# A change to a kernel

A Trainium2 kernel in raw Bass. Each change is traced through the code before it is run; then its result is given, and at the end why.

## The inputs

From the reference program:

~~~python
kernel_name = 'mk_adj_preln_d2_adj_512_f775d3'
~~~

The reference program's inputs, by name, type and shape:

~~~text
x: float32 [4096, 512]
adj: int32 [4096, 4096]
L0_gnn_W: float32 [512, 512]
L0_gnn_a_src: float32 [8, 64]
L0_gnn_a_dst: float32 [8, 64]
L1_gnn_W_self: float32 [512, 512]
L1_gnn_b_self: float32 [512]
L1_gnn_W_nb: float32 [512, 512]
L1_gnn_b_nb: float32 [512]
L1_gnn_W_comb: float32 [1024, 512]
L1_gnn_b_comb: float32 [512]
~~~

## The kernel

This version passes the check below. Parts that the changes do not touch are left out, as marked.

~~~python
import concourse.bass as bass
from concourse import mybir
from contextlib import ExitStack
F32 = mybir.dt.float32
BF16 = mybir.dt.bfloat16
FP16 = mybir.dt.float16
I32 = mybir.dt.int32
ALU = mybir.AluOpType
ACT = mybir.ActivationFunctionType
AX = mybir.AxisListType
RMAX = bass.bass_isa.ReduceOp.max
P = 128
F = 512
FC = F // P
H = 8
D = F // H
DE = D + 1
PP, PM = 3, 2
VP, VALW = PP * DE, (PP + PM) * DE
GSCALE = 2.0 ** 4
MSCALE = 2.0 ** 8
SLOPE = 0.2
EPS = 1e-5
BIG = float(2 ** 60)
IB = 1024
KB = IB // P
IB1 = 512
G = 2
LG = 4
RS, RM = 8, 4
BANKS = 8
def build(nc, x, adj, W, a_src, a_dst, W_self, b_self, W_nb, b_nb, W_comb, b_comb, out):
    N = x.shape[0]
    NT = N // P
    NB = N // IB
    NB1 = N // IB1
    NG = NT // G
    NL = NT // LG
    JQ = N // 4
    TQ = JQ // P
    TI = IB1 // P
    CB = TQ * TI * P // 1024
    def dram(name, shape, dt):
        return nc.dram_tensor(name, shape, dt, kind="Internal").ap()
    maskT = dram("maskT_dram", (N, N), BF16)
    diag_raw = dram("diag_dram", (P, NT, P), BF16)
    s_rows = dram("s_rows_dram", (NB, H, IB), F32)
    vals = dram("vals_dram", (H, P, NT, VALW), BF16)
    attn = dram("attn_dram", (NB, H, P, KB * D), F32)
    x1_self = dram("x1_self_dram", (NT, P, 2, F), F32)
    w1_dram = dram("w1_dram", (P, 2 * FC * F + F), F32)
    whole = ExitStack()
    with whole:
        def sem(name):
            return whole.enter_context(nc.semaphore(name))
        def sb(ctx, name, shape, dt):
            return ctx.enter_context(nc.sbuf_tensor(name, shape, dt))
        PS = whole.enter_context(nc.psum_tensor("PS", [P, BANKS, 512], F32))
# ... lines 59 to 62 left out
        d_s = sb(whole, "d_s", [P, NT, 2 * H], F32)
        deg = sb(whole, "deg", [P, NT], F32)
        rdeg = sb(whole, "rdeg", [P, NT], F32)
        a_i = sb(whole, "a_i", [P, H, NT], F32)
        c_i = sb(whole, "c_i", [P, H, NT], F32)
        bias_j = sb(whole, "bias_j", [P, NB, H, NT], F32)
        front = ExitStack()
        XH = sb(front, "XH", [P, NT, F], F32)
        with ExitStack() as ctx:
            Wl = sb(ctx, "Wl", [P, FC, F], F32)
            WT = sb(ctx, "WT", [P, FC, F], F32)
            Wa = sb(ctx, "Wa", [P, FC, 2 * H], F32)
            a_blk = sb(ctx, "a_blk", [P, FC, 2 * H], F32)
            rstd = sb(ctx, "rstd", [P, NT], F32)
# ... lines 77 to 91 left out
            XP = 4
# ... lines 93 to 109 left out
                def _(sp):
                    sp.dma_start(Wl[:], W.rearrange("(c p) f -> p c f", p=P)).then_inc(w_in, 16)
                    n = NT // XP
                    for i in range(XP):
                        sp.dma_start(XH[:, i * n:(i + 1) * n, :],
                                     x[i * n * P:(i + 1) * n * P, :].rearrange("(t p) f -> p t f", p=P)).then_inc(x_in[i], 16)
                    for half in range(2):
                        sp.wait_ge(dg_cast, half)
                        sp.dma_start(dg_in[:], diagonal(adj, half * (NT // 2), NT // 2)).then_inc(dg_ld, 16)
                    with sp.Fori(0, NB1) as b:
                        for q in range(4):
                            sp.wait_ge(mask_ready, b * 4 + q + 1)
                            sp.dma_start(adj_in[:, q % 2],
                                         adj[bass.ds(b * IB1, IB1), q * JQ:(q + 1) * JQ].rearrange("(t p) c -> p t c", p=P)
                                         ).then_inc(adj_ld[q % 2], 16)
                @block.gpsimd
                def _(pool):
                    nc.gpsimd.memset(a_blk[:], 0.0).then_inc(a_cleared, 1)
                    nc.gpsimd.memset(identf[:], 0.0).then_inc(ident_set, 1)
                    nc.gpsimd.memset(identb[:], 0.0).then_inc(ident_set, 1)
                    pool.wait_ge(ident_set, 2)
                    for m in (identf, identb):
                        nc.gpsimd.affine_select(out=m[:], in_=m[:], compare_op=ALU.not_equal, fill=1.0, base=0,
                                                pattern=[[-1, P]], channel_multiplier=1).then_inc(ident_set, 1)
                    pool.wait_ge(dg_copied, 2)
                    pool.dma_start(diag_raw, dg_T[:]).then_inc(dg_out, 16)
                    for i in range(2):
                        pool.wait_ge(stage_out[i], 16 * 2 * NB1 + 16)
                    pool.dma_start(diagonal(maskT, 0, NT), dg_0[:]).then_inc(dg_out, 16)
                    pool.wait_ge(dg_out, 32)
# ... lines 140 to 293 left out
                            for k in range(FC):
                                nc.tensor.matmul(PS[:, B_H, :], h0T[:, q % 2, k, :], WT[:, k, :], start=k == 0, stop=k == FC - 1)
                            for k in range(FC):
                                last = nc.tensor.matmul(PS[:, B_DS, 0:2 * H], h0T[:, q % 2, k, :], Wa[:, k, :],
                                                        start=k == 0, stop=k == FC - 1)
                            last.then_inc(h_ps, 1)
        with ExitStack() as ctx:
            bp = sb(ctx, "bp", [P, H, NT], F32)
            bm = sb(ctx, "bm", [P, H, NT], F32)
            dc = sb(ctx, "dc", [P, H, NT], F32)
            t_i = sb(ctx, "t_i", [P, H, NT], F32)
            lk = sb(ctx, "lk", [P, H, NT], F32)
            dmax = sb(ctx, "dmax", [P, H], F32)
            dall = sb(ctx, "dall", [P, H], F32)
            s_T = sb(ctx, "s_T", [NT, H, P], F32)
            val = sb(ctx, "val", [P, 2, 2, NT, DE], F32)
            parts = sb(ctx, "parts", [P, 2, NT, VALW], BF16)
            Wp = sb(ctx, "Wp", [P, FC, F], F32)
            WpT = sb(ctx, "WpT", [P, FC, F], F32)
            Wc = sb(ctx, "Wc", [P, FC, F], F32)
            fused = sb(ctx, "fused", [P, 2 * FC + 1, F], F32)
            bcol = sb(ctx, "bcol", [P, 2 * FC], F32)
            bwide = sb(ctx, "bwide", [P, 2 * FC, P], F32)
            bc_row = sb(ctx, "bc_row", [P, F], F32)
            dmax_ready, dall_ready, small, exp_done, sT_ps, sT_ready, s_out = (
                sem(n) for n in ("dmax_ready", "dall_ready", "small", "exp_done", "sT_ps", "sT_ready", "s_out"))
            val_ready, hi_ready, rest_ready, mid_ready, minus_ready, plus_ready = (
                sem(n) for n in ("val_ready", "hi_ready", "rest_ready", "mid_ready", "minus_ready", "plus_ready"))
            parts_out = [sem(f"parts_out{i}") for i in range(2)]
            b_in, wide, fused_ps, fused_copied, fused_out = (sem(n) for n in ("b_in", "wide", "fused_ps", "fused_copied", "fused_out"))
            wp_in = [sem(f"wp_in{i}") for i in range(2)]
            wc_in = [sem(f"wc_in{i}") for i in range(2)]
            B_W, B_BIAS = 2, 7
            d_v = d_s[:, :, 0:H].rearrange("p t h -> p h t")
            s_v = d_s[:, :, H:2 * H].rearrange("p t h -> p h t")
            dall_b = dall[:].unsqueeze(2).to_broadcast([P, H, NT])
# ... lines 330 to 332 left out
            with nc.Block() as block:
                @block.sync
                def _(sp):
                    for e in range(2):
                        sp.sem_inc(parts_out[e], 16)
                    sp.dma_start(Wp[:], W_self.rearrange("(c p) f -> p c f", p=P)).then_inc(wp_in[0], 16)
                    sp.dma_start(Wc[:], W_comb[0:F, :].rearrange("(c p) f -> p c f", p=P)).then_inc(wc_in[0], 16)
                    sp.wait_ge(sT_ready, 1)
                    for b in range(NB):
                        sp.dma_start(s_rows[b].rearrange("h (k p) -> k h p", p=P), s_T[b * KB:(b + 1) * KB]).then_inc(s_out, 16)
                    for h in range(H):
                        if h == 1:
                            sp.wait_ge(fused_ps, 1)
                            sp.dma_start(Wp[:], W_nb.rearrange("(c p) f -> p c f", p=P)).then_inc(wp_in[1], 16)
                        if h == 3:
                            sp.wait_ge(fused_ps, 2)
                            sp.dma_start(Wc[:], W_comb[F:2 * F, :].rearrange("(c p) f -> p c f", p=P)).then_inc(wc_in[1], 16)
                        sp.wait_ge(minus_ready, h + 1)
                        sp.wait_ge(plus_ready, h + 3)
                        sp.dma_start(vals[h], parts[:, h % 2]).then_inc(parts_out[h % 2], 16)
                    sp.wait_ge(wide, 2)
                    sp.dma_start(w1_dram, fused[:].rearrange("p k f -> p (k f)")).then_inc(fused_out, 16)
                    for e in range(2):
                        sp.wait_ge(parts_out[e], 16 + 16 * (H // 2))
                    sp.wait_ge(s_out, 16 * NB)
                    sp.wait_ge(fused_out, 16)
                @block.gpsimd
                def _(pool):
                    with nc.allow_non_contiguous_dma(reason="bias columns"):
                        pool.dma_start(bcol[:, 0:FC], b_self.rearrange("(c p) -> p c", p=P)).then_inc(b_in, 16)
                        pool.dma_start(bcol[:, FC:], b_nb.rearrange("(c p) -> p c", p=P)).then_inc(b_in, 16)
                    pool.dma_start(bc_row[:], b_comb.rearrange("(o f) -> o f", o=1).to_broadcast([P, F])).then_inc(b_in, 16)
                    pool.wait_ge(dmax_ready, 1)
                    nc.gpsimd.partition_all_reduce(dall[:], dmax[:], P, RMAX).then_inc(dall_ready, 1)
                    pool.wait_ge(b_in, 48)
                    nc.gpsimd.tensor_copy(bwide[:], bcol[:].unsqueeze(2).to_broadcast([P, 2 * FC, P])).then_inc(wide, 1)
                    pool.sem_inc(plus_ready, 2)
                    with pool.Fori(0, H // 2) as hp:
                        for e in range(2):
                            pool.wait_ge(mid_ready, hp * 2 + e + 1)
                            nc.gpsimd.tensor_tensor(part(e, 2), val[:, e, 0], part(e, 1), ALU.subtract).then_inc(plus_ready, 1)
                @block.tensor
                def _(pe):
                    for h in range(H):
                        last = nc.tensor.transpose(PS[0:NT, h // 4, (h % 4) * P:(h % 4 + 1) * P], d_s[:, :, H + h], identf[:])
                    last.then_inc(sT_ps, 1)
                    for i in range(2):
                        pe.wait_ge(wp_in[i], 16)
                        if i:
                            pe.wait_ge(fused_copied, 2)
                        for k in range(FC):
                            for c in range(FC):
                                last = nc.tensor.transpose(PS[:, B_W + k, c * P:(c + 1) * P], Wp[:, c, k * P:(k + 1) * P], identf[:])
                        last.then_inc(fused_ps, 1)
                        pe.wait_ge(wc_in[i], 16)
                        pe.wait_ge(wide, 1)
                        for c in range(FC):
                            nc.tensor.matmul(PS[:, B_BIAS, :], bwide[:, i * FC + c, :], Wc[:, c, :],
                                             start=i == 0 and c == 0, stop=i == 1 and c == FC - 1)
                        pe.wait_ge(fused_copied, 2 * i + 1)
                        for k in range(FC):
                            for c in range(FC):
                                last = nc.tensor.matmul(PS[:, B_W + k, :], WpT[:, c, k * P:(k + 1) * P], Wc[:, c, :],
                                                        start=c == 0, stop=c == FC - 1)
                        last.then_inc(fused_ps, 1)
# ... lines 398 to 445 left out
                def _(act):
                    def copied(dst, b0, banks, done):
                        act.wait_ge(fused_ps, done)
                        nc.scalar.activation(dst, PS[:, b0:b0 + banks, :], ACT.Copy).then_inc(fused_copied, 1)
                    act.wait_ge(small, 1)
                    nc.scalar.activation(bp[:], dc[:], ACT.Exp).then_inc(exp_done, 1)
                    nc.scalar.activation(bm[:], dc[:], ACT.Exp, scale=SLOPE).then_inc(exp_done, 1)
                    act.wait_ge(small, 5)
                    nc.scalar.activation(a_i[:], a_i[:], ACT.Exp).then_inc(exp_done, 1)
                    nc.scalar.activation(c_i[:], c_i[:], ACT.Exp).then_inc(exp_done, 1)
                    for hp in range(H // 2):
                        def hi(e, s):
                            act.wait_ge(val_ready, hp * 4 + e * 2 + s + 1)
                            nc.scalar.activation(part(e, s * PP), val[:, e, s], ACT.Copy).then_inc(hi_ready, 1)
                        def mid(e):
                            act.wait_ge(rest_ready, hp * 2 + e + 1)
                            nc.scalar.activation(part(e, 1), val[:, e, 0], ACT.Copy).then_inc(mid_ready, 1)
                        act.wait_ge(parts_out[0], (hp + 1) * 16)
                        hi(0, 0)
                        hi(0, 1)
                        mid(0)
                        act.wait_ge(parts_out[1], (hp + 1) * 16)
                        hi(1, 0)
                        hi(1, 1)
                        mid(1)
                        i = hp // 2
                        if hp % 2 == 0:
                            copied(WpT[:], B_W, FC, 2 * i + 1)
                        else:
                            copied(fused[:, i * FC:(i + 1) * FC, :], B_W, FC, 2 * i + 2)
                    copied(fused[:, 2 * FC, :].unsqueeze(1), B_BIAS, 1, 4)
        front.close()
        R = NB * H
        with ExitStack() as ctx:
            mt = sb(ctx, "mt", [P, NT, IB], BF16)
            vt = sb(ctx, "vt", [P, NT, VALW], BF16)
            srow = sb(ctx, "srow", [P, 2, IB], F32)
            stp = sb(ctx, "stp", [P, RS, G, IB], BF16)
            mp = sb(ctx, "mp", [P, RM, G, IB], BF16)
            mm = sb(ctx, "mm", [P, RM, G, IB], BF16)
            acc = sb(ctx, "acc", [P, KB, PP + PM, DE], F32)
            whole_s = sb(ctx, "whole_s", [P, KB, 2, DE], F32)
            joined = sb(ctx, "joined", [P, KB, DE], F32)
            rden = sb(ctx, "rden", [P, KB], F32)
            minus1 = sb(ctx, "minus1", [P, KB], F32)
            o_sb = sb(ctx, "o_sb", [P, KB, D], F32)
            mt_ld = [sem(f"mt_ld{i}") for i in range(2)]
            vt_ld = [sem(f"vt_ld{i}") for i in range(2)]
            srow_ld, srow_used, step_ready, mp_ready, mm_ready, bank_done, acc_ready, acc_free, join, o_out, set_up = (
                sem(n) for n in ("srow_ld", "srow_used", "step_ready", "mp_ready", "mm_ready", "bank_done",
                                 "acc_ready", "acc_free", "join", "o_out", "set_up"))
            ROUND = NG * KB
            JOIN = 7
            bias_f = bias_j[:].rearrange("p b h t -> p (b h t)")
            with nc.Block() as block:
                @block.sync
                def _(sp):
                    def load_srow(b, h):
                        r = b * H + h
                        sp.wait_ge(srow_ld, (r + 1) * 16)
                        sp.wait_ge(srow_used, r + 1)
                        sp.dma_start(srow[:, bass.ds(r % 2, 1)].rearrange("p o i -> p (o i)"),
                                     s_rows[bass.ds(b, 1), bass.ds(h, 1)].rearrange("o q i -> (o q) i").to_broadcast([P, IB])
                                     ).then_inc(srow_ld, 16)
                    def load_groups(b, h, with_mask):
                        r = b * H + h
                        for l in range(NL):
                            js = slice(l * LG, (l + 1) * LG)
                            sp.wait_ge(bank_done, r * ROUND + (l + 1) * (LG // G) * KB)
                            sp.wait_ge(vt_ld[l % 2], (r * (NL // 2) + l // 2 + 1) * 16)
                            sp.dma_start(vt[:, js, :], vals[bass.ds(h, 1), :, js, :].rearrange("o p t c -> (o p) t c")
                                         ).then_inc(vt_ld[l % 2], 16)
                            if with_mask:
                                sp.wait_ge(mt_ld[l % 2], (b * (NL // 2) + l // 2 + 1) * 16)
                                sp.dma_start(mt[:, js, :], maskT[l * LG * P:(l + 1) * LG * P, bass.ds(b * IB, IB)]
                                             .rearrange("(t p) i -> p t i", p=P)).then_inc(mt_ld[l % 2], 16)
                    for ld in (srow_ld, *vt_ld, *mt_ld):
                        sp.sem_inc(ld, 16)
                    with sp.Fori(0, NB) as b:
                        load_srow(b, 0)
                        load_groups(b, 0, True)
                        with sp.Fori(1, H) as h:
                            load_srow(b, h)
                            load_groups(b, h, False)
                @block.scalar
                def _(act):
                    act.sem_inc(srow_used, 2)
                    act.sem_inc(acc_ready, KB)
                    def steps(r, c):
                        for u in range(RS):
                            act.wait_ge(mp_ready, r * NG + c * RS + u + 1)
                            for j in range(G):
                                last = nc.scalar.activation(stp[:, u, j, :], srow[:, bass.ds(r % 2, 1)].rearrange("p o i -> p (o i)"),
                                                            ACT.Relu, bias=bias_f[:, bass.ds(r * NT + c * (RS * G) + u * G + j, 1)])
                            last.then_inc(step_ready, 1)
                    def copy_out(r):
                        act.wait_ge(acc_free, r + 1)
                        for k in range(KB):
                            act.wait_ge(bank_done, (r + 2) * ROUND - KB + k + 1)
                            nc.scalar.activation(acc[:, k].rearrange("p q c -> p (q c)"), PS[:, k, 0:VALW],
                                                 ACT.Copy).then_inc(acc_ready, 1)
                    def store(r):
                        act.wait_ge(join, (r + 1) * JOIN)
                        act.dma_start(attn.rearrange("b h p c -> (b h) p c")[bass.ds(r, 1)].rearrange("o p c -> (o p) c"),
                                      o_sb[:].rearrange("p k c -> p (k c)")).then_inc(o_out, 16)
                    act.sem_inc(o_out, 16)
                    act.wait_ge(srow_ld, 32)
                    steps(0, 0)
                    with act.Fori(1, NG // RS) as c:
                        steps(0, c)
                    with act.Fori(1, R) as r:
                        act.wait_ge(srow_ld, (r + 2) * 16)
                        steps(r, 0)
                        act.wait_ge(step_ready, r * NG)
                        act.sem_inc(srow_used, 1)
                        copy_out(r - 1)
                        with act.Fori(1, NG // RS) as c:
                            steps(r, c)
                        store(r - 1)
                    copy_out(R - 1)
                    store(R - 1)
                    act.wait_ge(o_out, (R + 1) * 16)
                @block.vector
                def _(dve):
                    dve.sem_inc(mp_ready, RS)
                    with dve.Fori(0, NB) as b:
                        with dve.Fori(0, H) as h:
                            with dve.Fori(0, NG // RS) as c:
                                def group(u):
                                    return (b * H + h) * NG + c * RS + u, mt[:, bass.ds(c * (RS * G) + u * G, G), :]
                                def plus(u):
                                    n, m_ = group(u)
                                    l = u * G // LG
                                    dve.wait_ge(step_ready, n + 1)
                                    dve.wait_ge(mt_ld[l % 2], (b * (NL // 2) + c * (RS * G // LG // 2) + l // 2 + 2) * 16)
                                    dve.wait_ge(bank_done, ROUND - (RM - 1) * KB + n * KB)
                                    nc.vector.tensor_tensor(mp[:, u % RM], stp[:, u], m_, ALU.min).then_inc(mp_ready, 1)
                                def minus(u):
                                    n, m_ = group(u)
                                    dve.wait_ge(mp_ready, n + RS + 1)
                                    nc.vector.tensor_tensor(mm[:, u % RM], m_, mp[:, u % RM], ALU.subtract).then_inc(mm_ready, 1)
                                for u in range(0, RS, 2):
                                    plus(u)
                                    plus(u + 1)
                                    minus(u)
                                    minus(u + 1)
# ... lines 592 to 616 left out
                def _(pool):
                    nc.gpsimd.memset(minus1[:], -1.0).then_inc(set_up, 1)
                    pool.wait_ge(set_up, 1)
                    pool.sem_inc(acc_free, 1)
# ... lines 621 to 637 left out
                            pool.wait_ge(o_out, (r + 1) * 16)
                            step(7, nc.gpsimd.tensor_tensor(o_sb[:], joined[:, :, 0:D], rden[:].unsqueeze(2).to_broadcast([P, KB, D]),
                                                            ALU.mult))
        layer1 = ExitStack()
        gh = sb(layer1, "gh", [P, NT, F], FP16)
        gl = sb(layer1, "gl", [P, NT, F], FP16)
        m1a = sb(layer1, "m1a", [P, NT, IB1], BF16)
        m1_ld = [whole.enter_context(nc.semaphore(f"m1_ld{i}")) for i in range(2)]
        m1_dg = [whole.enter_context(nc.semaphore(f"m1_dg{i}")) for i in range(2)]
        def load_mask(sp, m1_, e, b, count):
            sp.dma_start(m1_[:], maskT[:, bass.ds(b * IB1, IB1)].rearrange("(t p) i -> p t i", p=P)).then_inc(m1_ld[e], 16)
            sp.wait_ge(m1_ld[e], count * 16)
            for ti in range(TI):
                sp.dma_start(m1_[:, bass.ds(b * TI + ti, 1), ti * P:(ti + 1) * P],
                             diag_raw[:, bass.ds(b * TI + ti, 1), :]).then_inc(m1_dg[e], 16)
        with ExitStack() as ctx:
            x1 = sb(ctx, "x1", [P, 2, KB, F], F32)
            at = sb(ctx, "at", [P, 2, H, KB, D], F32)
            w1 = sb(ctx, "w1", [P, 2 * FC * F + F], F32)
            wsc = w1[:, 0:FC * F].rearrange("p (k f) -> p k f", k=FC)
            wnc = w1[:, FC * F:2 * FC * F].rearrange("p (k f) -> p k f", k=FC)
            bias_row = w1[:, 2 * FC * F:]
            h1 = sb(ctx, "h1", [P, 2, F], F32)
            h1T = sb(ctx, "h1T", [P, 2, FC, P], F32)
            sf = sb(ctx, "sf", [P, 2, F], F32)
            stats1 = sb(ctx, "stats1", [P, KB, 6], F32)
            mv1 = sb(ctx, "mv1", [P, KB, 2], F32)
            ve1, sd1, tmp1 = (sb(ctx, n, [P, KB], F32) for n in ("ve1", "sd1", "tmp1"))
            gate = sb(ctx, "gate", [P, 1], F32)
            rstd1 = sb(ctx, "rstd1", [P, 2, KB], F32)
            nmr1 = sb(ctx, "nmr1", [P, 2, KB], F32)
            in_ld = [sem(f"in_ld{i}") for i in range(2)]
            w1_ld, x1_ready, st1, sd1_ready, ln_ready, h1_ready, hT_ps, hT_ready, both_ps, self_ready, gh_ready, gl_ready = (
                sem(n) for n in ("w1_ld", "x1_ready", "st1", "sd1_ready", "ln_ready", "h1_ready", "hT_ps", "hT_ready",
                                 "both_ps", "self_ready", "gh_ready", "gl_ready"))
            x1_out = [sem(f"x1_out{i}") for i in range(2)]
            sf_out = [sem(f"sf_out{i}") for i in range(2)]
            LN = 7
            PAIR = 2 * KB
            NPAIR = NB // 2
            with nc.Block() as block:
                @block.sync
                def _(sp):
                    def load(b, e):
                        sp.dma_start(x1[:, e], x[bass.ds(b * IB, IB), :].rearrange("(k p) f -> p k f", p=P)).then_inc(in_ld[e], 16)
                        sp.dma_start(at[:, e].rearrange("p h k d -> p h (k d)"),
                                     attn[bass.ds(b, 1)].rearrange("o h p c -> (o p) h c")).then_inc(in_ld[e], 16)
                    def store(b, bp, e):
                        sp.wait_ge(x1_ready, (b + 1) * KB)
                        sp.dma_start(x1_self[bass.ds(b * KB, KB), :, 0, :].rearrange("k p f -> p k f"), x1[:, e]).then_inc(x1_out[e], 16)
                        for k in range(KB):
                            sp.wait_ge(self_ready, 2 + b * KB + k + 1)
                            sp.dma_start(x1_self[bass.ds(b * KB + k, 1), :, 1, :].rearrange("o p f -> (o p) f"),
                                         sf[:, k % 2]).then_inc(sf_out[k % 2], 16)
                        sp.wait_ge(x1_out[e], (bp + 2) * 16)
                    for e in range(2):
                        sp.sem_inc(x1_out[e], 16)
                        sp.sem_inc(sf_out[e], 16)
                    load(0, 0)
                    sp.dma_start(w1[:], w1_dram).then_inc(w1_ld, 16)
                    load(1, 1)
                    load_mask(sp, m1a, 0, 0, 1)
                    with sp.Fori(0, NPAIR - 1) as bp:
                        for e in range(2):
                            store(bp * 2 + e, bp, e)
                            load(bp * 2 + e + 2, e)
                    for e in range(2):
                        store(NB - 2 + e, NPAIR - 1, e)
                    for e in range(2):
                        sp.wait_ge(sf_out[e], 16 * NT // 2 + 16)
                @block.vector
                def _(dve):
                    def residual(b, bp, e, k):
                        if k == 0:
                            dve.wait_ge(in_ld[e], (bp + 1) * 32)
                        nc.vector.tensor_tensor(x1[:, e, k].rearrange("p (h d) -> p h d", d=D),
                                                x1[:, e, k].rearrange("p (h d) -> p h d", d=D),
                                                at[:, e, :, k, :], ALU.add).then_inc(x1_ready, 1)
                        dve.wait_ge(x1_ready, b * KB + k + 1)
                        nc.vector.bn_stats(stats1[:, k], x1[:, e, k]).then_inc(st1, 1)
                    def coefficients(b, e):
                        dve.wait_ge(st1, b * 2 * KB + KB)
                        nc.vector.memset(gate[:], 0.0)
                        for k in range(KB):
                            nc.vector.bn_aggr(mv1[:, k], stats1[:, k]).then_inc(st1, 1)
                        dve.wait_ge(st1, (b + 1) * 2 * KB)
                        def ln(n, ins):
                            ins.then_inc(ln_ready, 1)
                            dve.wait_ge(ln_ready, b * LN + n)
                        ln(1, nc.vector.tensor_scalar(ve1[:], mv1[:, :, 1], EPS, None, ALU.add))
                        dve.wait_ge(sd1_ready, b + 1)
                        ln(2, nc.vector.reciprocal(rstd1[:, e], sd1[:]))
                        ln(3, nc.vector.tensor_tensor(tmp1[:], rstd1[:, e], rstd1[:, e], ALU.mult))
# ... lines 731 to 735 left out
                    def products_out(b, k):
                        t = b * KB + k
                        dve.wait_ge(both_ps, t + 3)
                        dve.wait_ge(sf_out[k % 2], (b * (KB // 2) + k // 2 + 1) * 16)
                        nc.vector.tensor_tensor(sf[:, k % 2], PS[:, 2 + k % 2, :], bias_row, ALU.add).then_inc(self_ready, 1)
                        dve.wait_ge(gh_ready, t + 1)
                        nc.vector.scalar_tensor_tensor(out=gl[:, bass.ds(t, 1)].rearrange("p o f -> p (o f)"), in0=PS[:, 4 + k % 2, :],
                                                       scalar=GSCALE, in1=gh[:, bass.ds(t, 1)].rearrange("p o f -> p (o f)"),
                                                       op0=ALU.mult, op1=ALU.subtract).then_inc(gl_ready, 1)
                    def tiles(b, bp, e, ahead):
                        for k in range(KB):
                            if ahead and k < KB // 2:
                                residual(b + 1, bp + e, 1 - e, 2 * k)
                                residual(b + 1, bp + e, 1 - e, 2 * k + 1)
                            if ahead and k == KB // 2:
                                coefficients(b + 1, 1 - e)
                            products_out(b, k)
                    dve.sem_inc(self_ready, 2)
                    dve.sem_inc(gl_ready, 2)
                    for k in range(KB):
                        residual(0, 0, 0, k)
                    coefficients(0, 0)
                    dve.wait_ge(w1_ld, 16)
                    with dve.Fori(0, NPAIR - 1) as bp:
                        tiles(bp * 2, bp, 0, True)
                        tiles(bp * 2 + 1, bp, 1, True)
                    tiles(NB - 2, NPAIR - 1, 0, True)
                    tiles(NB - 1, NPAIR - 1, 1, False)
                @block.scalar
                def _(act):
                    def root(b):
                        act.wait_ge(ln_ready, b * LN + 1)
                        nc.scalar.activation(sd1[:], ve1[:], ACT.Sqrt).then_inc(sd1_ready, 1)
                    def normalise(t, p):
                        e, k = p // KB, p % KB
                        act.wait_ge(hT_ps, t + 1)
                        nc.scalar.activation(h1[:, k % 2], x1[:, e, k], ACT.Relu, bias=nmr1[:, e, k:k + 1],
                                             scale=rstd1[:, e, k:k + 1]).then_inc(h1_ready, 1)
                    def transposed(t, p):
                        act.wait_ge(hT_ps, t + 3)
                        act.wait_ge(both_ps, t + 1)
                        nc.scalar.activation(h1T[:, p % 2], PS[:, p % 2, :].rearrange("p (k c) -> p k c", k=FC), ACT.Copy).then_inc(hT_ready, 1)
                    def high(t, p):
                        act.wait_ge(both_ps, t + 3)
                        nc.scalar.activation(gh[:, bass.ds(t, 1)].rearrange("p o f -> p (o f)"), PS[:, 4 + p % 2, :], ACT.Copy,
                                             scale=GSCALE).then_inc(gh_ready, 1)
                    def tiles(bp, last):
                        t0 = bp * PAIR
                        for p in range(PAIR):
                            if p == KB // 2 + 1:
                                root(bp * 2 + 1)
                                act.wait_ge(ln_ready, (bp * 2 + 2) * LN)
                            if p == KB + KB // 2 + 1 and not last:
                                root(bp * 2 + 2)
                                act.wait_ge(ln_ready, (bp * 2 + 3) * LN)
                            if p > 0:
                                high(t0 + p - 1, p - 1)
                            if p < PAIR - 1 or not last:
                                transposed(t0 + p + 1, p + 1)
                            if p < PAIR - 2 or not last:
                                normalise(t0 + p + 2, (p + 2) % PAIR)
                        high(t0 + PAIR - 1, PAIR - 1)
                    root(0)
                    act.wait_ge(ln_ready, LN)
                    act.sem_inc(hT_ready, 2)
                    normalise(0, 0)
# ... lines 802 to 807 left out
                def _(pe):
                    def transposes(t, k):
                        pe.wait_ge(h1_ready, t + 1)
                        pe.wait_ge(hT_ready, t + 1)
                        for c in range(FC):
                            last = nc.tensor.transpose(PS[:, k % 2, c * P:(c + 1) * P], h1[:, k % 2, c * P:(c + 1) * P], identf[:])
                        last.then_inc(hT_ps, 1)
                    def products(t, k):
                        pe.wait_ge(hT_ready, t + 3)
                        pe.wait_ge(self_ready, t + 1)
                        pe.wait_ge(gl_ready, t + 1)
                        for w_, bank in ((wsc, 2), (wnc, 4)):
                            for c in range(FC):
                                last = nc.tensor.matmul(PS[:, bank + k % 2, :], h1T[:, k % 2, c, :], w_[:, c, :], start=c == 0, stop=c == FC - 1)
                        last.then_inc(both_ps, 1)
                    pe.sem_inc(hT_ps, 2)
                    pe.sem_inc(both_ps, 2)
                    pe.wait_ge(w1_ld, 16)
                    transposes(0, 0)
                    with pe.Fori(0, NB - 1) as b:
                        for k in range(KB):
                            transposes(b * KB + k + 1, k + 1)
                            products(b * KB + k, k)
                    for k in range(KB):
                        t = (NB - 1) * KB + k
                        if k < KB - 1:
                            transposes(t + 1, k + 1)
                        products(t, k)
        with ExitStack() as ctx:
            m1b = sb(ctx, "m1b", [P, NT, IB1], BF16)
            xs = sb(ctx, "xs", [P, 4, 2, F], F32)
            y = sb(ctx, "y", [P, F], F32)
            fin = sb(ctx, "fin", [P, 2, F], F32)
            xs_ld = [sem(f"xs_ld{i}") for i in range(TI)]
            fin_out = [sem(f"fin_out{i}") for i in range(2)]
            sum_ps, y_ready, fin_ready = (sem(n) for n in ("sum_ps", "y_ready", "fin_ready"))
            JL = 4
            with nc.Block() as block:
                @block.sync
                def _(sp):
                    load_mask(sp, m1b, 1, 1, 1)
                    with sp.Fori(0, NB1 // 2 - 1) as bp:
                        for e, m1_ in enumerate((m1a, m1b)):
                            sp.wait_ge(sum_ps, (bp * 2 + e + 1) * TI)
                            load_mask(sp, m1_, e, bp * 2 + 2 + e, bp + 2)
                @block.gpsimd
                def _(pool):
                    with pool.Fori(0, NB1) as b:
                        for ti in range(TI):
                            pool.wait_ge(fin_ready, b * TI + ti + 1)
                            pool.dma_start(xs[:, ti].rearrange("p s f -> p (s f)"),
                                           x1_self[bass.ds(b * TI + ti, 1)].rearrange("o p s f -> (o p) (s f)")).then_inc(xs_ld[ti], 16)
                @block.tensor
                def _(pe):
                    with pe.Fori(0, NB1 // 2) as bp:
                        for e, m1_ in enumerate((m1a, m1b)):
                            pe.wait_ge(m1_dg[e], (bp + 1) * 16 * TI)
                            for ti in range(TI):
                                pe.wait_ge(y_ready, (bp * 2 + e) * TI + ti + 1)
                                def tiles(j0, first, last_):
                                    for j in range(JL):
                                        for g_ in (gh, gl):
                                            ins = nc.tensor.matmul(
                                                PS[:, ti, :], m1_[:, bass.ds(j0 + j, 1), ti * P:(ti + 1) * P].rearrange("p o c -> p (o c)"),
                                                g_[:, bass.ds(j0 + j, 1), :].rearrange("p o c -> p (o c)"),
                                                start=first and j == 0 and g_ is gh, stop=last_ and j == JL - 1 and g_ is gl)
                                    return ins
                                tiles(0, True, False)
                                with pe.Fori(JL, NT - JL, JL) as j0:
                                    tiles(j0, False, False)
                                tiles(NT - JL, False, True).then_inc(sum_ps, 1)
                @block.vector
                def _(dve):
                    dve.sem_inc(fin_ready, TI)
                    dve.sem_inc(y_ready, TI)
                    with dve.Fori(0, NB1) as b:
                        for ti in range(TI):
                            t = b * TI + ti
                            dve.wait_ge(xs_ld[ti], (b + 1) * 16)
                            dve.wait_ge(fin_ready, t + TI)
                            dve.wait_ge(sum_ps, t + 1)
                            nc.vector.scalar_tensor_tensor(out=y[:], in0=PS[:, ti, :], scalar=rdeg[:, bass.ds(t, 1)],
                                                           in1=xs[:, ti, 1, :], op0=ALU.mult, op1=ALU.add).then_inc(y_ready, 1)
                            dve.wait_ge(y_ready, t + TI + 1)
                            dve.wait_ge(fin_out[ti % 2], (b * (TI // 2) + ti // 2 + 1) * 16)
                            nc.vector.scalar_tensor_tensor(out=fin[:, ti % 2], in0=y[:], scalar=0.0, in1=xs[:, ti, 0, :],
                                                           op0=ALU.max, op1=ALU.add).then_inc(fin_ready, 1)
                @block.scalar
                def _(act):
                    for e in range(2):
                        act.sem_inc(fin_out[e], 16)
                    with act.Fori(0, NB1) as b:
                        for ti in range(TI):
                            t = b * TI + ti
                            act.wait_ge(fin_ready, t + TI + 1)
                            act.dma_start(out[bass.ds(t * P, P), :], fin[:, ti % 2]).then_inc(fin_out[ti % 2], 16)
                    for e in range(2):
                        act.wait_ge(fin_out[e], NT // 2 * 16 + 16)
        layer1.close()
_INS = ["x", "adj", "L0_gnn_W", "L0_gnn_a_src", "L0_gnn_a_dst", "L1_gnn_W_self", "L1_gnn_b_self",
        "L1_gnn_W_nb", "L1_gnn_b_nb", "L1_gnn_W_comb", "L1_gnn_b_comb"]
def kernel(**inputs):
# ... lines 910 to 915 left out
    for name in _INS:
        a = _np.ascontiguousarray(inputs[name])
        arrays[f"in_{name}_dram"] = a
        args.append(nc.dram_tensor(f"in_{name}_dram", a.shape, _mybir.dt.from_np(a.dtype), kind="ExternalInput").ap())
    out = nc.dram_tensor("out_0_dram", inputs["x"].shape, _mybir.dt.float32, kind="ExternalOutput").ap()
# ... lines 921 to 924 left out
~~~

## The check

Each version is built for the chip and then run in the instruction-level simulator with its race detector on. The run must end, and the outputs must be finite and agree with the reference within bounds. A version can fail by a data race, a semaphore race, a deadlock, NaN or inf, wrong values, a read of memory that it has not written, or a refusal by the build. The simulator fills memory that was never written with NaN and refuses most reads of bytes that still belong to an earlier tile.

## Change 1, to the kernel above

~~~diff
--- before.py
+++ after.py
@@ -48,7 +48,6 @@
     vals = dram("vals_dram", (H, P, NT, VALW), BF16)
     attn = dram("attn_dram", (NB, H, P, KB * D), F32)
     x1_self = dram("x1_self_dram", (NT, P, 2, F), F32)
-    w1_dram = dram("w1_dram", (P, 2 * FC * F + F), F32)
     whole = ExitStack()
     with whole:
         def sem(name):
@@ -66,8 +65,11 @@
         a_i = sb(whole, "a_i", [P, H, NT], F32)
         c_i = sb(whole, "c_i", [P, H, NT], F32)
         bias_j = sb(whole, "bias_j", [P, NB, H, NT], F32)
-        front = ExitStack()
-        XH = sb(front, "XH", [P, NT, F], F32)
+        region = sb(whole, "region", [P, NT * F], F32)
+        XH = region[:].rearrange("p (t f) -> p t f", t=NT)
+        mt = region[:].bitcast(BF16).rearrange("p (t i) -> p t i", t=NT)
+        x1 = region[:, 0:2 * KB * F].rearrange("p (e k f) -> p e k f", e=2, k=KB)
+        m1a = region[:, 2 * KB * F:].bitcast(BF16).rearrange("p (t i) -> p t i", t=NT)
         with ExitStack() as ctx:
             Wl = sb(ctx, "Wl", [P, FC, F], F32)
             WT = sb(ctx, "WT", [P, FC, F], F32)
@@ -297,6 +299,7 @@
                                 last = nc.tensor.matmul(PS[:, B_DS, 0:2 * H], h0T[:, q % 2, k, :], Wa[:, k, :],
                                                         start=k == 0, stop=k == FC - 1)
                             last.then_inc(h_ps, 1)
+        fused = sb(whole, "fused", [P, 2 * FC + 1, F], F32)
         with ExitStack() as ctx:
             bp = sb(ctx, "bp", [P, H, NT], F32)
             bm = sb(ctx, "bm", [P, H, NT], F32)
@@ -307,20 +310,20 @@
             dall = sb(ctx, "dall", [P, H], F32)
             s_T = sb(ctx, "s_T", [NT, H, P], F32)
             val = sb(ctx, "val", [P, 2, 2, NT, DE], F32)
-            parts = sb(ctx, "parts", [P, 2, NT, VALW], BF16)
             Wp = sb(ctx, "Wp", [P, FC, F], F32)
             WpT = sb(ctx, "WpT", [P, FC, F], F32)
             Wc = sb(ctx, "Wc", [P, FC, F], F32)
-            fused = sb(ctx, "fused", [P, 2 * FC + 1, F], F32)
             bcol = sb(ctx, "bcol", [P, 2 * FC], F32)
             bwide = sb(ctx, "bwide", [P, 2 * FC, P], F32)
             bc_row = sb(ctx, "bc_row", [P, F], F32)
+            sb(ctx, "clear", [P, 256], F32)
+            parts = sb(ctx, "parts", [P, 2, NT, VALW], BF16)
             dmax_ready, dall_ready, small, exp_done, sT_ps, sT_ready, s_out = (
                 sem(n) for n in ("dmax_ready", "dall_ready", "small", "exp_done", "sT_ps", "sT_ready", "s_out"))
             val_ready, hi_ready, rest_ready, mid_ready, minus_ready, plus_ready = (
                 sem(n) for n in ("val_ready", "hi_ready", "rest_ready", "mid_ready", "minus_ready", "plus_ready"))
             parts_out = [sem(f"parts_out{i}") for i in range(2)]
-            b_in, wide, fused_ps, fused_copied, fused_out = (sem(n) for n in ("b_in", "wide", "fused_ps", "fused_copied", "fused_out"))
+            b_in, wide, fused_ps, fused_copied = (sem(n) for n in ("b_in", "wide", "fused_ps", "fused_copied"))
             wp_in = [sem(f"wp_in{i}") for i in range(2)]
             wc_in = [sem(f"wc_in{i}") for i in range(2)]
             B_W, B_BIAS = 2, 7
@@ -340,7 +343,7 @@
                     sp.wait_ge(sT_ready, 1)
                     for b in range(NB):
                         sp.dma_start(s_rows[b].rearrange("h (k p) -> k h p", p=P), s_T[b * KB:(b + 1) * KB]).then_inc(s_out, 16)
-                    for h in range(H):
+                    for h in range(H - 1):
                         if h == 1:
                             sp.wait_ge(fused_ps, 1)
                             sp.dma_start(Wp[:], W_nb.rearrange("(c p) f -> p c f", p=P)).then_inc(wp_in[1], 16)
@@ -350,12 +353,9 @@
                         sp.wait_ge(minus_ready, h + 1)
                         sp.wait_ge(plus_ready, h + 3)
                         sp.dma_start(vals[h], parts[:, h % 2]).then_inc(parts_out[h % 2], 16)
-                    sp.wait_ge(wide, 2)
-                    sp.dma_start(w1_dram, fused[:].rearrange("p k f -> p (k f)")).then_inc(fused_out, 16)
-                    for e in range(2):
-                        sp.wait_ge(parts_out[e], 16 + 16 * (H // 2))
+                    sp.wait_ge(parts_out[0], 16 + 16 * (H // 2))
+                    sp.wait_ge(parts_out[1], 16 * (H // 2))
                     sp.wait_ge(s_out, 16 * NB)
-                    sp.wait_ge(fused_out, 16)
                 @block.gpsimd
                 def _(pool):
                     with nc.allow_non_contiguous_dma(reason="bias columns"):
@@ -474,10 +474,19 @@
                         else:
                             copied(fused[:, i * FC:(i + 1) * FC, :], B_W, FC, 2 * i + 2)
                     copied(fused[:, 2 * FC, :].unsqueeze(1), B_BIAS, 1, 4)
-        front.close()
+        m1_ld = [whole.enter_context(nc.semaphore(f"m1_ld{i}")) for i in range(2)]
+        m1_dg = [whole.enter_context(nc.semaphore(f"m1_dg{i}")) for i in range(2)]
+        def load_mask(sp, m1_, e, b, count):
+            sp.dma_start(m1_[:], maskT[:, bass.ds(b * IB1, IB1)].rearrange("(t p) i -> p t i", p=P)).then_inc(m1_ld[e], 16)
+            sp.wait_ge(m1_ld[e], count * 16)
+            for ti in range(TI):
+                sp.dma_start(m1_[:, bass.ds(b * TI + ti, 1), ti * P:(ti + 1) * P],
+                             diag_raw[:, bass.ds(b * TI + ti, 1), :]).then_inc(m1_dg[e], 16)
+        x_ld = [whole.enter_context(nc.semaphore(f"x_ld{i}")) for i in range(2)]
+        def load_x(sp, b, e):
+            sp.dma_start(x1[:, e], x[bass.ds(b * IB, IB), :].rearrange("(k p) f -> p k f", p=P)).then_inc(x_ld[e], 16)
         R = NB * H
         with ExitStack() as ctx:
-            mt = sb(ctx, "mt", [P, NT, IB], BF16)
             vt = sb(ctx, "vt", [P, NT, VALW], BF16)
             srow = sb(ctx, "srow", [P, 2, IB], F32)
             stp = sb(ctx, "stp", [P, RS, G, IB], BF16)
@@ -524,9 +533,14 @@
                     with sp.Fori(0, NB) as b:
                         load_srow(b, 0)
                         load_groups(b, 0, True)
+                        sp.wait_ge(parts_out[1], 16 + 16 * (H // 2))
                         with sp.Fori(1, H) as h:
                             load_srow(b, h)
                             load_groups(b, h, False)
+                    sp.wait_ge(mm_ready, R * NG)
+                    for e in range(2):
+                        load_x(sp, e, e)
+                    load_mask(sp, m1a, 0, 0, 1)
                 @block.scalar
                 def _(act):
                     act.sem_inc(srow_used, 2)
@@ -551,8 +565,10 @@
                     act.sem_inc(o_out, 16)
                     act.wait_ge(srow_ld, 32)
                     steps(0, 0)
+                    act.dma_start(vals[H - 1], parts[:, 1]).then_inc(parts_out[1], 16)
                     with act.Fori(1, NG // RS) as c:
                         steps(0, c)
+                    act.wait_ge(parts_out[1], 16 + 16 * (H // 2))
                     with act.Fori(1, R) as r:
                         act.wait_ge(srow_ld, (r + 2) * 16)
                         steps(r, 0)
@@ -641,22 +657,9 @@
         layer1 = ExitStack()
         gh = sb(layer1, "gh", [P, NT, F], FP16)
         gl = sb(layer1, "gl", [P, NT, F], FP16)
-        m1a = sb(layer1, "m1a", [P, NT, IB1], BF16)
-        m1_ld = [whole.enter_context(nc.semaphore(f"m1_ld{i}")) for i in range(2)]
-        m1_dg = [whole.enter_context(nc.semaphore(f"m1_dg{i}")) for i in range(2)]
-        def load_mask(sp, m1_, e, b, count):
-            sp.dma_start(m1_[:], maskT[:, bass.ds(b * IB1, IB1)].rearrange("(t p) i -> p t i", p=P)).then_inc(m1_ld[e], 16)
-            sp.wait_ge(m1_ld[e], count * 16)
-            for ti in range(TI):
-                sp.dma_start(m1_[:, bass.ds(b * TI + ti, 1), ti * P:(ti + 1) * P],
-                             diag_raw[:, bass.ds(b * TI + ti, 1), :]).then_inc(m1_dg[e], 16)
         with ExitStack() as ctx:
-            x1 = sb(ctx, "x1", [P, 2, KB, F], F32)
             at = sb(ctx, "at", [P, 2, H, KB, D], F32)
-            w1 = sb(ctx, "w1", [P, 2 * FC * F + F], F32)
-            wsc = w1[:, 0:FC * F].rearrange("p (k f) -> p k f", k=FC)
-            wnc = w1[:, FC * F:2 * FC * F].rearrange("p (k f) -> p k f", k=FC)
-            bias_row = w1[:, 2 * FC * F:]
+            wsc, wnc, bias_row = fused[:, 0:FC, :], fused[:, FC:2 * FC, :], fused[:, 2 * FC, :]
             h1 = sb(ctx, "h1", [P, 2, F], F32)
             h1T = sb(ctx, "h1T", [P, 2, FC, P], F32)
             sf = sb(ctx, "sf", [P, 2, F], F32)
@@ -666,9 +669,9 @@
             gate = sb(ctx, "gate", [P, 1], F32)
             rstd1 = sb(ctx, "rstd1", [P, 2, KB], F32)
             nmr1 = sb(ctx, "nmr1", [P, 2, KB], F32)
-            in_ld = [sem(f"in_ld{i}") for i in range(2)]
-            w1_ld, x1_ready, st1, sd1_ready, ln_ready, h1_ready, hT_ps, hT_ready, both_ps, self_ready, gh_ready, gl_ready = (
-                sem(n) for n in ("w1_ld", "x1_ready", "st1", "sd1_ready", "ln_ready", "h1_ready", "hT_ps", "hT_ready",
+            at_ld = [sem(f"at_ld{i}") for i in range(2)]
+            x1_ready, st1, sd1_ready, ln_ready, h1_ready, hT_ps, hT_ready, both_ps, self_ready, gh_ready, gl_ready = (
+                sem(n) for n in ("x1_ready", "st1", "sd1_ready", "ln_ready", "h1_ready", "hT_ps", "hT_ready",
                                  "both_ps", "self_ready", "gh_ready", "gl_ready"))
             x1_out = [sem(f"x1_out{i}") for i in range(2)]
             sf_out = [sem(f"sf_out{i}") for i in range(2)]
@@ -678,10 +681,9 @@
             with nc.Block() as block:
                 @block.sync
                 def _(sp):
-                    def load(b, e):
-                        sp.dma_start(x1[:, e], x[bass.ds(b * IB, IB), :].rearrange("(k p) f -> p k f", p=P)).then_inc(in_ld[e], 16)
+                    def load_attention(b, e):
                         sp.dma_start(at[:, e].rearrange("p h k d -> p h (k d)"),
-                                     attn[bass.ds(b, 1)].rearrange("o h p c -> (o p) h c")).then_inc(in_ld[e], 16)
+                                     attn[bass.ds(b, 1)].rearrange("o h p c -> (o p) h c")).then_inc(at_ld[e], 16)
                     def store(b, bp, e):
                         sp.wait_ge(x1_ready, (b + 1) * KB)
                         sp.dma_start(x1_self[bass.ds(b * KB, KB), :, 0, :].rearrange("k p f -> p k f"), x1[:, e]).then_inc(x1_out[e], 16)
@@ -693,14 +695,13 @@
                     for e in range(2):
                         sp.sem_inc(x1_out[e], 16)
                         sp.sem_inc(sf_out[e], 16)
-                    load(0, 0)
-                    sp.dma_start(w1[:], w1_dram).then_inc(w1_ld, 16)
-                    load(1, 1)
-                    load_mask(sp, m1a, 0, 0, 1)
+                    load_attention(0, 0)
+                    load_attention(1, 1)
                     with sp.Fori(0, NPAIR - 1) as bp:
                         for e in range(2):
                             store(bp * 2 + e, bp, e)
-                            load(bp * 2 + e + 2, e)
+                            load_x(sp, bp * 2 + e + 2, e)
+                            load_attention(bp * 2 + e + 2, e)
                     for e in range(2):
                         store(NB - 2 + e, NPAIR - 1, e)
                     for e in range(2):
@@ -709,7 +710,8 @@
                 def _(dve):
                     def residual(b, bp, e, k):
                         if k == 0:
-                            dve.wait_ge(in_ld[e], (bp + 1) * 32)
+                            dve.wait_ge(x_ld[e], (bp + 1) * 16)
+                            dve.wait_ge(at_ld[e], (bp + 1) * 16)
                         nc.vector.tensor_tensor(x1[:, e, k].rearrange("p (h d) -> p h d", d=D),
                                                 x1[:, e, k].rearrange("p (h d) -> p h d", d=D),
                                                 at[:, e, :, k, :], ALU.add).then_inc(x1_ready, 1)
@@ -755,7 +757,6 @@
                     for k in range(KB):
                         residual(0, 0, 0, k)
                     coefficients(0, 0)
-                    dve.wait_ge(w1_ld, 16)
                     with dve.Fori(0, NPAIR - 1) as bp:
                         tiles(bp * 2, bp, 0, True)
                         tiles(bp * 2 + 1, bp, 1, True)
@@ -822,7 +823,6 @@
                         last.then_inc(both_ps, 1)
                     pe.sem_inc(hT_ps, 2)
                     pe.sem_inc(both_ps, 2)
-                    pe.wait_ge(w1_ld, 16)
                     transposes(0, 0)
                     with pe.Fori(0, NB - 1) as b:
                         for k in range(KB):
@@ -836,7 +836,6 @@
         with ExitStack() as ctx:
             m1b = sb(ctx, "m1b", [P, NT, IB1], BF16)
             xs = sb(ctx, "xs", [P, 4, 2, F], F32)
-            y = sb(ctx, "y", [P, F], F32)
             fin = sb(ctx, "fin", [P, 2, F], F32)
             xs_ld = [sem(f"xs_ld{i}") for i in range(TI)]
             fin_out = [sem(f"fin_out{i}") for i in range(2)]
@@ -884,13 +883,12 @@
                         for ti in range(TI):
                             t = b * TI + ti
                             dve.wait_ge(xs_ld[ti], (b + 1) * 16)
-                            dve.wait_ge(fin_ready, t + TI)
+                            dve.wait_ge(fin_out[ti % 2], (b * (TI // 2) + ti // 2 + 1) * 16)
                             dve.wait_ge(sum_ps, t + 1)
-                            nc.vector.scalar_tensor_tensor(out=y[:], in0=PS[:, ti, :], scalar=rdeg[:, bass.ds(t, 1)],
+                            nc.vector.scalar_tensor_tensor(out=fin[:, ti % 2], in0=PS[:, ti, :], scalar=rdeg[:, bass.ds(t, 1)],
                                                            in1=xs[:, ti, 1, :], op0=ALU.mult, op1=ALU.add).then_inc(y_ready, 1)
                             dve.wait_ge(y_ready, t + TI + 1)
-                            dve.wait_ge(fin_out[ti % 2], (b * (TI // 2) + ti // 2 + 1) * 16)
-                            nc.vector.scalar_tensor_tensor(out=fin[:, ti % 2], in0=y[:], scalar=0.0, in1=xs[:, ti, 0, :],
+                            nc.vector.scalar_tensor_tensor(out=fin[:, ti % 2], in0=fin[:, ti % 2], scalar=0.0, in1=xs[:, ti, 0, :],
                                                            op0=ALU.max, op1=ALU.add).then_inc(fin_ready, 1)
                 @block.scalar
                 def _(act):
~~~

### Trace

1. The diff in order.
 - `w1_dram` is dropped.
 - `XH` and the `front` stack become a whole-kernel `region` with views `XH`, `mt`, `x1`, `m1a`.
 - `fused` moves to `whole`, allocated before the value block.
 - `parts` moves to the end of the value block, behind a dummy `clear` of 256 floats.
 - `fused_out` and the store to `w1_dram` go, and the sync loop stores heads 0 to 6 only. The closing wait on `parts_out[1]` is lowered.
 - `load_mask`, `m1_ld` and `m1_dg` move up; `x_ld` and `load_x` are new.
 - In the attention block, sync gains a wait on `parts_out[1]` and, at its end, a wait on `mm_ready`, two x loads and a mask load. Scalar gains the store `vals[H - 1]` from `parts[:, 1]` and a wait.
 - In layer 1, `w1` becomes views of `fused`, `in_ld` splits into `x_ld` and `at_ld`, and the `w1_ld` waits go.
 - In the last block `y` becomes `fin[:, ti % 2]` and the `fin_out` wait moves earlier.

2. Sizes of the views. `m1a` takes NT*512 bf16 from `region` past 2*8*512 = 8192 floats. So (NT*512 - 8192)*2 = NT*512, which gives NT = 32, N = 4096, NB = 4, R = 32, NG = 16, NL = 8. `region` is 65536 bytes per partition, `mt` 32*1024*2 = 65536, `x1` 32768, `m1a` 32768. The views tile exactly.

3. Space, value block. Printed whole tiles: region 65536, d_s 2048, deg and rdeg 256, a_i and c_i 2048, bias_j 4096, fused 18432, together 92416. `identf` and `identb` add 768 if they are [P, P]; their lines are left out. That makes 93184.
 Block tiles, as running offsets: five [P,H,NT] tiles 5120, dmax and dall 5184, s_T 9280, val (33280) 42560, Wp/WpT/Wc 67136, bcol 67168, bwide 71264, bc_row 73312, clear 74336, parts (2*32*325*2 = 41600) 115936.
 The total is 209120 against about 208 KiB usable (the Trainium skill's SBUF page: 224 KiB less 16 KiB scratch). Growth over the passing peak is the 1024 of `clear`. It fits by about 3,700 on printed lines; anything further in lines 59 to 62 is unseen.

4. Space, attention block, same base after `fused`. Offsets: vt 0..20800, srow ..28992, stp ..61760, mp ..78144, mm ..94528, acc (8*5*65*4 = 10400) ..104928, whole_s ..109088, joined ..111168, rden ..111200, minus1 ..111232, o_sb ..113280. It fits.

5. Does the late read of `parts[:, 1]` meet a new tile? `parts` begins at 74336 and its second half spans 95136..115936. Compared with step 4, `mm` ends at 94528, 608 bytes below; without `clear` the half would begin at 94112 and touch `mm`. `vt`, `srow`, `stp`, `mp` and `mm` are therefore clear of it. `acc` (above byte 95136), `whole_s`, `joined`, `rden`, `minus1` and `o_sb` all lie in it. Each first write needs an order with the DMA.

6. `acc`: its writer is `copy_out(r - 1)`, first at r = 1, after `act.wait_ge(parts_out[1], 16 + 16 * (H // 2))` = 80. Value-block increments are 16 initially, then heads 1, 3, 5: 64. The scalar DMA brings 80, so no other increment meets the wait. `acc` is ordered. Work derived from real `acc` data comes later too, although the joining lines 621 to 637 are left out.

7. `minus1`: the first statement of the gpsimd body is `nc.gpsimd.memset(minus1[:], -1.0).then_inc(set_up, 1)`, with no wait before it. It writes 111200..111232, byte 16064 of `parts[:, 1]`. A token tile is 650 bytes, so this is tile 24, bytes 464..496, columns 232 to 247 of the 325.
 Scalar meanwhile runs `act.wait_ge(srow_ld, 32)` and `steps(0, 0)`, then `act.dma_start(vals[H - 1], parts[:, 1])`. `srow_ld` is raised by sync. `steps(0, 0)` waits for `mp_ready` 1 to 8, met by DVE's `sem_inc(mp_ready, RS)`. Neither comes from gpsimd after the memset, and gpsimd does not wait on `parts_out`. Engines run in parallel and meet only through semaphores, so nothing orders the write and the read.

8. Could an allocator detail separate them? `minus1` lies 16064 bytes inside the half from below and 4704 from above. Padding tiles to 32 bytes moves these by tens of bytes at most. Both blocks stack on the same whole-kernel tiles, so hidden tiles there shift both equally. The overlap stands.
 Its effect: the memset is short and unblocked, while the DMA sits behind sixteen activations of 1024 elements. The -1.0 normally lands first and head 7's stored parts carry it in 16 columns of tile 24. The values are at risk as well, but the unordered pair exists on any schedule.

9. `vals[7]` readers: sync waits for `parts_out[1]` at 80 before heads 1 to 7, and b = 0, h = 0 reads only `vals[0]`. Scalar can reach the DMA from the initial counts and `srow` loads, so there is no cycle. This closes.

10. `region` reuse: does the x load overwrite `mt` early? `sp.wait_ge(mm_ready, R * NG)` = 512 equals DVE's count of `minus`, and every `plus` precedes its `minus` through the `mp_ready` wait. All `mt` reads are done. The `m1a` load then waits `m1_ld[0]` at 16 before the diagonal patches. In layer 1, `store` waits `x1_ready` and `x1_out` before `load_x`, and its `self_ready` waits place it after the products that consumed h1T. `x_ld[e]` and `at_ld[e]` each count 16 per trip, matching `(bp + 1) * 16`.

11. `fused`: scalar copies fill it in the value block, and the removed `wide` wait only guarded the deleted DMA. Its bias write is partly in left-out lines; it stays in that block, before layer 1. The views have the shapes [P,4,512] and [P,512] that the matmuls and adds use.

12. `fin` in place of `y`: at b = 0, ti = 0 the wait on `fin_out[0]` is 16, from the initial increment. At ti = 2 it is 32, after the first store. The second instruction waits `y_ready` t+5 before reading, and same-index elementwise in-place use reads each element before writing it. The removed `fin_ready` wait guarded `y` only. This closes.

13. Weighing: space, counts and region views hold on printed lines. The pool memset of `minus1` against the scalar queue's DMA read of `parts[:, 1]` is unordered on every schedule and comes at the start of the attention block, ahead of any output comparison. The forecast is a data race in SBUF, with corrupted head 7 values behind it.

Verdict before the run: it fails with a data race (chance of passing: 4 in 100).

### Result

The version failed with a data race.

~~~text
RaceCondition: Single-core race (core 0)
READ(parts) without proper synchronization with prior op WRITE(minus1) which is Pool instruction #31, but this READ is only synchronized with Pool instructions through #30. The current op is SDMA packets on HWDGE queue of Activation (qActDynamicHW) engines 0,1,2,3,4,5,6,7,8,9,10,11,12,13,14,15 (#48 on engine 0).
Prior Instruction I-2857 :  PL Memset out=[dt.float32@minus1_set:[[8, 128], [1, 8]]] mode=Const constant=3212836864  update:S[set_up]++1
Current Instruction I-1769 : ACT DMACopy out=[dt.bfloat16@vals_dram_set+9318400:[[10400, 128], [1, 10400]]] in=[dt.bfloat16@parts_set+10400:[[20800, 128], [1, 10400]]] queue=qActDynamicHW mode=Copy oob_is_err=True cce_op=AluOpType.bypass single_packet=False ant_dge_precooked=True  update:S[parts_out1]+=16
~~~

## Trying a fix

Step 7 found this fault. `WRITE(minus1)`, Pool instruction #31, is its memset; the `READ(parts)`, at offset 10400 elements, is the `vals[H - 1]` DMA, synchronized only through #30. Pool needs the wait at 80 before its first write, which also covers its later tiles.

~~~diff
--- before.py
+++ after.py
@@ -632,4 +632,5 @@
                 @block.gpsimd
                 def _(pool):
+                    pool.wait_ge(parts_out[1], 16 + 16 * (H // 2))
                     nc.gpsimd.memset(minus1[:], -1.0).then_inc(set_up, 1)
                     pool.wait_ge(set_up, 1)
~~~

`parts_out[1]` reaches 80 only when the scalar queue's DMA has finished, so the memset and all later Pool writes follow its read. Scalar reaches that DMA from `srow_ld` and the initial `mp_ready`, and needs `acc_free` only afterwards, so the wait closes no cycle. No tile moves. What remains is a fault in the later buffer reuse that this early race hid, or one in left-out lines; the printed counts there hold. Chance of passing: 86 in 100.

The patched version passed the check.

The run confirms the placing of the wait: the memset now follows the DMA's read. This cures the fault; the patched version was not run on a chip. It gives up only the overlap of Pool's set-up with that DMA. "Pool needs the wait" is too strong, since `minus1` outside the half would also do. Every later Pool instruction of that body stands behind the wait; which tiles these instructions write rests partly on left-out lines 621 to 637.

## Why change 1 failed

The deciding rule comes from the Trainium skill's overview page: engines run in parallel and synchronize only through semaphores, so unordered accesses to the same bytes, at least one of them a write, are a hazard. A chip can store wrong values: the bytes are truly shared, and a memset landing before the DMA reads them puts foreign bits into `vals[7]` (not run). In the starting kernel sync stored every head inside the value block and waited for both `parts_out`, before `minus1` existed.

The trace in hindsight. The forecast was right. Step 7 decided it, on the offsets of steps 3 to 5.

Step 3 is false in "Growth over the passing peak is the 1024 of `clear`". With the whole-kernel `region` and `fused`, the last block is larger: 93184 + 65536 (`gh`, `gl`) + 32768 + 16384 + 4096 = 211968. That leaves about 860 bytes, not about 3,700, and is 3872 above the starting kernel's value block of 208096. The trace never summed that block.

Step 8 is loose in "carry it in 16 columns": the bits of -1.0 as fp32 are 3212836864, so eight columns get their upper half and eight get 0.

Step 3 rested on left-out lines for the identities, step 6 for the joins, step 11 for the bias write. The failing run and the pass of the patched version settle the doubts about space and `acc` for the checker.

To carry over. When an access of a tile, such as a DMA read, is moved past the end of its allocation block, lay out the next block byte by byte. Check that each engine's first write of every tile in that range, constants set by an opening memset included, is ordered after that access, for example by its own wait or through another engine that waited.
